# A change to a kernel

A Trainium2 kernel in Tile. Each change is traced through the code before it is run; then its result is given, and at the end why.

## The reference

~~~python
import numpy as np
import jax
import jax.numpy as jnp
def _softmax(x, axis=-1):
    return jax.nn.softmax(x, axis=axis)
def _gelu(x):
    return jax.nn.gelu(x, approximate=True)
def _silu(x):
    return jax.nn.silu(x)
def _sigmoid(x):
    return jax.nn.sigmoid(x)
def _layernorm(x, axis=-1, eps=1e-05):
    m = jnp.mean(x, axis=axis, keepdims=True)
    v = jnp.var(x, axis=axis, keepdims=True)
    return (x - m) / jnp.sqrt(v + eps)
def _scatter_add(tgt, idx, src, axis=0):
    return tgt.at[idx].add(src)
def _segment_sum(src, seg, n):
    return jax.ops.segment_sum(src, seg, n)
kernel_name = 'mk_seq_preln_d1_jaxref_r4_56402a'
def setup_inputs(seed: int=0):
    np.random.seed(seed)
    _w = jnp.asarray
    def _L0_attn_setup():
        import jax, jax.numpy as jnp
        import numpy as np
        EMBED_DIM = 512
        NUM_HEADS = 32
        HEAD_DIM = EMBED_DIM // NUM_HEADS
        BATCH = 2
        SEQ_LEN = 512
        key = jax.random.key(seed)
        ks = jax.random.split(key, 5)
        scale = 1.0 / np.sqrt(EMBED_DIM)
        x = jax.random.normal(ks[0], (BATCH, SEQ_LEN, EMBED_DIM), dtype=jnp.float32)
        Wq = jax.random.normal(ks[1], (EMBED_DIM, EMBED_DIM), dtype=jnp.float32) * scale
        Wk = jax.random.normal(ks[2], (EMBED_DIM, EMBED_DIM), dtype=jnp.float32) * scale
        Wv = jax.random.normal(ks[3], (EMBED_DIM, EMBED_DIM), dtype=jnp.float32) * scale
        Wo = jax.random.normal(ks[4], (EMBED_DIM, EMBED_DIM), dtype=jnp.float32) * scale
        return {'x': x, 'Wq': Wq, 'Wk': Wk, 'Wv': Wv, 'Wo': Wo}
    _L0_attn_in = _L0_attn_setup()
    def _L0_ffn_setup():
        import jax, jax.numpy as jnp
        import numpy as np
        HIDDEN = 512
        INTER = 1376
        LUT_SIZE = 16
        def _ghost_linear(x, idx, lut):
            w = lut[idx]
            return jnp.einsum('bsh,oh->bso', x, w)
        key = jax.random.key(seed)
        k_x, k_lut, k_g, k_u, k_d = jax.random.split(key, 5)
        x = jax.random.normal(k_x, (2, 1024, HIDDEN), dtype=jnp.float32)
        lut = jax.random.normal(k_lut, (LUT_SIZE,), dtype=jnp.float32) * 0.02
        gate_idx = jax.random.randint(k_g, (INTER, HIDDEN), 0, LUT_SIZE, dtype=jnp.int32)
        up_idx = jax.random.randint(k_u, (INTER, HIDDEN), 0, LUT_SIZE, dtype=jnp.int32)
        down_idx = jax.random.randint(k_d, (HIDDEN, INTER), 0, LUT_SIZE, dtype=jnp.int32)
        return {'x': x, 'lut': lut, 'gate_idx': gate_idx, 'up_idx': up_idx, 'down_idx': down_idx}
    _L0_ffn_in = _L0_ffn_setup()
    _d = {'L0_attn_x': _L0_attn_in['x'], 'L0_attn_Wq': _L0_attn_in['Wq'], 'L0_attn_Wk': _L0_attn_in['Wk'], 'L0_attn_Wv': _L0_attn_in['Wv'], 'L0_attn_Wo': _L0_attn_in['Wo'], 'L0_ffn_lut': _L0_ffn_in['lut'], 'L0_ffn_gate_idx': _L0_ffn_in['gate_idx'], 'L0_ffn_up_idx': _L0_ffn_in['up_idx'], 'L0_ffn_down_idx': _L0_ffn_in['down_idx']}
    _x0 = _d['L0_attn_x']
    _d['L0_attn_x'] = jax.random.normal(jax.random.fold_in(jax.random.key(seed), 1), (2, 2048, 512), dtype=_x0.dtype)
    del _x0
    return _d
def reference(L0_attn_x, L0_attn_Wq, L0_attn_Wk, L0_attn_Wv, L0_attn_Wo, L0_ffn_lut, L0_ffn_gate_idx, L0_ffn_up_idx, L0_ffn_down_idx):
    def _L0_attn_ref(x, Wq, Wk, Wv, Wo):
        import jax, jax.numpy as jnp
        import numpy as np
        EMBED_DIM = 512
        NUM_HEADS = 32
        HEAD_DIM = EMBED_DIM // NUM_HEADS
        BATCH = 2
        SEQ_LEN = 512
        q = jnp.einsum('bse,ef->bsf', x, Wq)
        k = jnp.einsum('bse,ef->bsf', x, Wk)
        v = jnp.einsum('bse,ef->bsf', x, Wv)
        qT = jnp.swapaxes(q, 1, 2)
        kT = jnp.swapaxes(k, 1, 2)
        vT = jnp.swapaxes(v, 1, 2)
        attn_scores = jnp.einsum('bes,bfs->bef', qT, kT) / np.sqrt(HEAD_DIM)
        attn_weights = jax.nn.softmax(attn_scores, axis=-1)
        attn_output = jnp.einsum('bef,bfs->bes', attn_weights, vT)
        attn_output = jnp.swapaxes(attn_output, 1, 2)
        return jnp.einsum('bse,ef->bsf', attn_output, Wo)
    def _L0_ffn_ref(x, lut, gate_idx, up_idx, down_idx):
        import jax, jax.numpy as jnp
        import numpy as np
        HIDDEN = 512
        INTER = 1376
        LUT_SIZE = 16
        def _ghost_linear(x, idx, lut):
            w = lut[idx]
            return jnp.einsum('bsh,oh->bso', x, w)
        gate = _ghost_linear(x, gate_idx, lut)
        up = _ghost_linear(x, up_idx, lut)
        h = jax.nn.silu(gate) * up
        return _ghost_linear(h, down_idx, lut)
    x = L0_attn_x
    x = x + _L0_attn_ref(_layernorm(x, axis=-1), L0_attn_Wq, L0_attn_Wk, L0_attn_Wv, L0_attn_Wo)
    x = x + _L0_ffn_ref(_layernorm(x, axis=-1), L0_ffn_lut, L0_ffn_gate_idx, L0_ffn_up_idx, L0_ffn_down_idx)
    return x
_drawn_inputs = setup_inputs
def setup_inputs(seed=0):
    import zlib
    import numpy as np
    out = dict(_drawn_inputs(seed))
    spreads = {}
    factors = {}
    for name, (base, spread) in spreads.items():
        noise = np.random.default_rng([zlib.crc32(name.encode()), seed]).standard_normal(out[name].shape)
        drawn = base * np.exp(spread * noise) if base else spread * noise
        out[name] = jnp.asarray(drawn.astype(out[name].dtype))
    for name, factor in factors.items():
        out[name] = (out[name] * factor).astype(out[name].dtype)
    return out
~~~

## The kernel

This version passes the check below. Parts that the changes do not touch are left out, as marked.

~~~python
# ... lines 1 to 4 stand in the diff
from concourse import mybir
from concourse._compat import with_exitstack
from concourse.masks import make_identity
F32 = mybir.dt.float32
BF16 = mybir.dt.bfloat16
I32 = mybir.dt.int32
I16 = mybir.dt.int16
AF = mybir.ActivationFunctionType
ALU = mybir.AluOpType
AX = mybir.AxisListType
ENG = mybir.EngineType
PSUM = bass.MemoryType.PSUM
DRAM = bass.MemoryType.DRAM
P = 128
H = 256
EPS = 1e-5
QK_SCALE = 0.25
@with_exitstack
def tile_attn_ffn(
    ctx: ExitStack,
    tc: tile.TileContext,
    x: bass.AP,
    wq: bass.AP,
    wk: bass.AP,
    wvT: bass.AP,
    wo: bass.AP,
# ... lines 31 to 35 left out
):
    nc = tc.nc
    B, S, E = x.shape
    KB = E // P
    NLUT = lut.shape[1]
    INTER = down_idx.shape[0]
    J = 4
    CH = J * P
    NCH = B * S // CH
    CPB = S // CH
    NBLK = NCH * J
    NPR = NCH // 2
    FT = [(f, min(P, INTER - f)) for f in range(0, INTER, P)]
    NFT = len(FT)
    NPAIR = NFT // 2
    assert E == 512 and NLUT == 16 and S % CH == 0 and NFT == 2 * NPAIR + 1
    assert B == 2 and NCH == 8
    Q = 32
    xr = x.rearrange("b s e -> (b s) e").rearrange("(c p j) e -> c p j e", p=P, j=J)
    outr = out.rearrange("b s e -> (b s) e").rearrange("(c p j) e -> c p j e", p=P, j=J)
    ctx.enter_context(
        tc.manual_schedule(engines={ENG.PE, ENG.Activation, ENG.DVE, ENG.SP})
    )
    const = ctx.enter_context(tc.tile_pool(name="const", bufs=1))
    small = ctx.enter_context(tc.tile_pool(name="small", bufs=3))
    wdp = ctx.enter_context(tc.tile_pool(name="wdp", bufs=1))
    dram = ctx.enter_context(tc.tile_pool(name="dram", bufs=1, space=DRAM))
    ident = const.tile([P, P], F32, tag="ident", name="ident")
    lut_sb = const.tile([P, NLUT], F32, tag="lut", name="lut_sb")
    lut_x = const.tile([P, NLUT // 2], I32, tag="lutx", name="lut_x")
    eps_sb = const.tile([P, 1], F32, tag="eps", name="eps_sb")
    lut_i = lut_sb.bitcast(I32)
    wd = wdp.tile([P, NFT, E], F32, tag="wd", name="wd")
    x1d = dram.tile([NCH, P, J, E], F32, tag="x1d", name="x1d")
    nd = dram.tile([NCH, J, P, E], F32, tag="nd", name="nd")
    hd = dram.tile([NCH, NFT, P, CH], F32, tag="hd", name="hd")
    keep = tc.alloc_tile_pool(name="keep", bufs=1)
# ... lines 73 to 79 stand in the diff
        nc.vector.tensor_tensor(dest, a, b, ALU.subtract)
    def add(dest, a, b):
        nc.vector.tensor_tensor(dest, a, b, ALU.add)
    class Norm:
        def __init__(self, c, name):
            self.name = f"{name}{c}"
            self.rstd = const.tile([P, J], F32, tag=f"rstd_{self.name}", name=f"rstd_{self.name}")
            self.nmr = const.tile([P, J], F32, tag=f"nmr_{self.name}", name=f"nmr_{self.name}")
            self.minus, self.scale = -1.0, 1.0
        def stats(self, j, block):
            if j == 0:
                self.mv = small.tile([P, J, 2], F32, tag="mv", name=f"mv_{self.name}")
                self.r0 = small.tile([P, J], F32, tag="r0", name=f"r0_{self.name}")
                self.q = small.tile([P, J], F32, tag="q", name=f"q_{self.name}")
            st = small.tile([P, 6], F32, tag="st", name=f"st_{self.name}_{j}")
            nc.vector.bn_stats(st, block)
            nc.vector.bn_aggr(self.mv[:, j, :], st)
        def sums(self, j, total, block):
            if j == 0:
                self.mv = small.tile([P, J, 2], F32, tag="mv", name=f"mv_{self.name}")
                self.r0 = small.tile([P, J], F32, tag="r0", name=f"r0_{self.name}")
                self.q = small.tile([P, J], F32, tag="q", name=f"q_{self.name}")
            mean, var = self.mv[:, j, 0:1], self.mv[:, j, 1:2]
            junk = xnp.tile([P, E], BF16, tag="junk", name=f"junk_{self.name}_{j}", bufs=1)
            nc.scalar.mul(mean, total, -1.0 / E)
            nc.scalar.activation(junk, block, AF.Square, bias=mean, accum_out=var)
            self.minus, self.scale = 1.0, 1.0 / E
        def sqrt(self, a, b):
            nc.scalar.activation(self.r0[:, a:b], self.mv[:, a:b, 1], AF.Sqrt, bias=eps_sb, scale=self.scale)
        def rest(self, a, b):
# ... lines 110 to 113 left out
            nc.vector.reciprocal(r0, r0)
            if self.scale != 1.0:
                nc.vector.tensor_scalar_mul(var, var, self.scale)
            stt(q, var, EPS, r0, ALU.add, ALU.mult)
            stt(q, q, -0.5, r0, ALU.mult, ALU.mult)
            stt(rstd, q, 1.5, r0, ALU.add, ALU.mult)
            stt(nmr, mean, self.minus, rstd, ALU.mult, ALU.mult)
        def normed(self, j, block):
            xn = xnp.tile([P, E], F32, tag="xn", name=f"xn_{self.name}_{j}", bufs=4)
            nc.scalar.activation(
                xn, block, AF.Identity, bias=self.nmr[:, j : j + 1],
                scale=self.rstd[:, j : j + 1],
            )
            return xn
    class Job:
        def __init__(self, name, rows, cols, load, dest, after, gate):
            self.name, self.rows, self.cols = name, rows, cols
            self.load, self.dest, self.after, self.gate = load, dest, after, gate
        def fetch(self, queue=nc.gpsimd):
            self.idx = gub.tile([P, 1024], I32, tag="idx", name=f"idx_{self.name}", bufs=2)[
                : self.rows, : self.cols
            ]
            self.load(queue, self.idx)
        def cast(self):
            self.b3 = self.bits("b3", 2)
            nc.scalar.copy(self.b3, self.idx)
        def bits(self, tag, bufs):
            t = gub.tile([P, 1024], I16, tag=tag, name=f"{tag}_{self.name}", bufs=bufs)
            return t[: self.rows, : self.cols]
        def ops(self):
            rows, f, idx, b3 = self.rows, self.cols / 1024, self.idx, self.b3
            vec = nc.vector
            w = self.dest()
# ... lines 147 to 149 left out
            yield 0.2 + 0.54 * f
            vec.tensor_scalar(idx, idx, 31, 31, ALU.logical_shift_left, ALU.arith_shift_right)
            yield 0.1 + 0.55 * f
            vec.tensor_scalar(b3, b3, 8, None, ALU.bitwise_and)
            yield 0.1 + 0.27 * f
            masks = [None, b1, b2, b3]
            def pick(level, at, dest):
                if level == 1:
                    k = at // 2
                    vec.tensor_scalar(
                        dest.bitcast(I32), idx, lut_x[:rows, k : k + 1],
                        lut_i[:rows, at : at + 1], ALU.bitwise_and, ALU.bitwise_xor,
                    )
                    yield 0.2 + 0.55 * f
                    return
                yield from pick(level - 1, at, dest)
                half = 1 << (level - 1)
                t = gub.tile(
                    [P, 1024], F32, tag="pick", name=f"{self.name}_{level}_{at}", bufs=3
                )[:rows, : self.cols]
                yield from pick(level - 1, at + half, t)
                vec.copy_predicated(dest, masks[level - 1], t)
                yield 0.1 + 1.17 * f
            yield from pick(4, 0, w)
            yield from self.after()
    gu = {}
    passed = [0]
    def gu_job(f):
        f0, rows = FT[f]
        n = KB * rows
        def load(queue, idx):
            queue.dma_start(idx[:, :n], gate_idx[:, KB * f0 : KB * f0 + n])
            queue.dma_start(idx[:, n:], up_idx[:, KB * f0 : KB * f0 + n])
        def dest():
            gu[f] = {
                "w": wgu.tile([P, 2, KB, P], F32, tag="w", name=f"w_{f}"),
                "s": wgu.tile([P, 3, 2, P], F32, tag="s", name=f"s_{f}"),
            }
            flat = gu[f]["w"].rearrange("p g k r -> p (g k r)")[:, : 2 * n]
            gu[f]["flat"] = flat
            return flat
        def after():
            flat = gu[f]["flat"].rearrange("p (g k r) -> p g k r", g=2, k=KB)
            a11, a12 = flat[:, 0, 0:2, :], flat[:, 0, 2:4, :]
            a21, a22 = flat[:, 1, 0:2, :], flat[:, 1, 2:4, :]
            s1, s2, s4 = (gu[f]["s"][:, q, :, :rows] for q in range(3))
            for op, d, u, v in (
                (add, s1, a21, a22), (sub, s2, s1, a11), (sub, a21, a11, a21), (sub, s4, a12, s2)
            ):
                op(d, u, v)
                yield 0.42
            gu[f].update(
                {"11": a11, "12": a12, "S3": a21, "22": a22, "S1": s1, "S2": s2, "S4": s4}
            )
        return Job(f"gu{f}", P, 2 * n, load, dest, after, lambda: f < 2 + passed[0])
    def down_job(i):
        f0, rows = FT[2 * i]
        n = 2 if i < NPAIR else 1
        def load(queue, idx):
            queue.dma_start(
                idx.rearrange("p (o e) -> p o e", o=n),
                down_idx[f0 : f0 + n * rows, :].rearrange("(o p) e -> p o e", o=n),
            )
# ... lines 213 to 221 stand in the diff
                yield None
            if i == 0:
                job.cast()
            for k, cost in enumerate(job.ops()):
                yield cost
                if k == 9 and i + 1 < len(jobs):
                    jobs[i + 1].cast()
            if i + 2 < len(jobs):
                jobs[i + 2].fetch()
    lookup = looked_up()
    owed = [0.0]
    def pump(us):
        owed[0] = min(owed[0] + us, 2 * us + 1.0)
        while owed[0] > 0:
            cost = next(lookup, None)
            if cost is None:
                return
            owed[0] -= cost
    xc = [room(f"x{c}", f"x_{c}") for c in range(NCH)]
    for j in range(J):
        nc.sync.dma_start(xc[0][:, j, :], xr[0][:, j, :])
    nc.sync.dma_start(xc[1], xr[1])
    nc.sync.dma_start(lut_sb, lut.to_broadcast([P, NLUT]))
    for c in range(2, 4):
        nc.sync.dma_start(xc[c], xr[c])
    jobs[0].fetch(nc.sync)
    for c in range(4, NCH):
        nc.sync.dma_start(xc[c], xr[c])
    jobs[1].fetch(nc.sync)
    def load_weight(src, tag, name):
        t = room(tag, name)
        nc.sync.dma_start(t, src.rearrange("(k p) f -> p k f", p=P))
        return t
    nc.gpsimd.memset(eps_sb, EPS)
    make_identity(nc, ident)
    nc.scalar.activation(small.tile([P, 1], F32, tag="warm", name="warm"), eps_sb, AF.Sqrt)
    pps = tc.alloc_tile_pool(name="pps", bufs=1, space=PSUM)
    def bank(name):
        return pps.tile([P, E], F32, tag="ps", name=name, bufs=8)
    ln1 = [Norm(c, "a") for c in range(NCH)]
    ln2 = [Norm(c, "f") for c in range(NCH)]
    gp = {}
    STORED = 4
    def gram(c, j):
        b = c // CPB
        if c % CPB == 0 and j == 0:
            gp[b] = [bank(f"gp_{b}_{i}") for i in range(KB)]
        xn = ln1[c].normed(j, xc[c][:, j, :])
        if c >= STORED:
            nc.sync.dma_start(nd[c, j], xn)
        for i in range(KB):
            nc.tensor.matmul(
# ... lines 274 to 279 stand in the diff
        for i in range(KB):
            nc.scalar.copy(gs[b][:, i, i * P :], gp[b][i][:, i * P :])
    def gram_mirror(b):
        g = gs[b]
        for m in range(1, KB):
            ps = bank(f"gt_{b}_{m}")
            for i in range(m):
                nc.tensor.transpose(
                    ps[:, i * P : (i + 1) * P], g[:, i, m * P : (m + 1) * P], ident
                )
            nc.scalar.copy(g[:, m, : m * P], ps[:, : m * P])
    def stats1(c, *js):
        for j in js:
            ln1[c].stats(j, xc[c][:, j, :])
    stats1(0, 0)
    ln1[0].sqrt(0, 1)
    ln1[0].rest(0, 1)
    stats1(0, 1)
    gram(0, 0)
    ln1[0].sqrt(1, 2)
    stats1(0, 2)
    ln1[0].rest(1, 2)
    gram(0, 1)
    stats1(0, 3)
    ln1[0].sqrt(2, 4)
    ln1[0].rest(2, 4)
    gram(0, 2)
    gram(0, 3)
    for a in range(0, J, 2):
        stats1(1, a, a + 1)
# ... lines 310 to 315 stand in the diff
            if c + 1 < NCH and j < 2:
                for i in (2 * j, 2 * j + 1):
                    ln1[c + 1].stats(i, xc[c + 1][:, i, :])
                if j == 1:
                    ln1[c + 1].sqrt(0, J)
            elif c + 1 < NCH and j == 2:
# ... lines 322 to 327 stand in the diff
                nc.vector.tensor_tensor(
                    lut_x, lut_pairs[:, :, 0], lut_pairs[:, :, 1], ALU.bitwise_xor
                )
            if c == CPB and j == 1:
                gram_out(0)
# ... lines 333 to 419 stand in the diff
        m = m_sb[k // (J * CPB)]
        for i in range(KB):
            nc.tensor.matmul(
                ys[k], nTs[k][:, i, :], m[:, i, :], start=(i == 0), stop=(i == KB - 1)
            )
    def added(k):
        c, j = divmod(k, J)
        total = small.tile([P, 1], F32, tag="total", name=f"total_{k}")
        nc.vector.scalar_tensor_tensor(
            block(k), ys[k], 1.0, block(k), ALU.mult, ALU.add, accum_out=total
        )
        ln2[c].sums(j, total, block(k))
        if j == J - 1:
            ln2[c].sqrt(0, J)
            nc.sync.dma_start(x1d[c], xc[c])
    def f_normed(k):
        xfs[k] = ln2[k // J].normed(k % J, block(k))
    def f_turned(k, bank):
        c, j = k // J, k % J
        if j == 0:
            xb[c] = room(f"x{c - 1}" if c else "a0", f"xb_{c}")
        ps = bank(f"xt_{k}")
        for i in range(KB):
            nc.tensor.transpose(
                ps[:, i * P : (i + 1) * P], xfs[k][:, i * P : (i + 1) * P], ident
            )
        nc.scalar.copy(
            xb[c][:, :, j * P : (j + 1) * P], ps.rearrange("p (k t) -> p k t", k=KB)
        )
    def f_summed(p):
        r = {}
        def half(tag, h):
            if tag not in r:
                r[tag] = halves.get(tag)
                if r[tag] is None:
                    r[tag] = halves[tag] = room(tag, f"xT_{tag}")
            return r[tag][:, 2 * h : 2 * h + 2, :]
        t1, t2, t4 = (half(*at) for at in SUMS_AT[p])
        b11, b21 = xb[2 * p][:, 0:2, :], xb[2 * p][:, 2:4, :]
        b12, b22 = xb[2 * p + 1][:, 0:2, :], xb[2 * p + 1][:, 2:4, :]
        sub(t1, b12, b11)
        sub(t2, b22, t1)
        sub(b12, b22, b12)
        sub(t4, b21, t2)
        xs[p] = {"11": b11, "21": b21, "22": b22, "T3": b12, "T1": t1, "T2": t2, "T4": t4}
    halves = {}
    SUMS_AT = [
        [("a1", 0), ("a1", 1), ("a2", 0)],
        [("a2", 1), ("a3", 0), ("a3", 1)],
        [("sq0", 0), ("sq0", 1), ("sq1", 0)],
        [("sq1", 1), (f"x{NCH - 1}", 0), (f"x{NCH - 1}", 1)],
    ]
    def side(k, bank):
        if 0 <= k - 7 < NBLK:
            f_turned(k - 7, bank)
        if k - 1 < NBLK:
            added(k - 1)
        if k % J == 1 and 0 <= (k - 5) // J < NCH:
            ln2[(k - 5) // J].rest(0, J)
        if 0 <= k - 6 < NBLK:
            f_normed(k - 6)
# ... lines 481 to 503 stand in the diff
        return fps.tile([P, E], F32, tag=tag, name=name, bufs=2)
    def mm(ps, pairs, first):
        for i, (lhsT, rhs) in enumerate(pairs):
            nc.tensor.matmul(
                ps, lhsT, rhs, start=first and i == 0, stop=i == len(pairs) - 1,
                skip_group_check=not first,
            )
    class GateUp:
        def __init__(self, f, p):
            self.f, self.p, self.rows = f, p, FT[f][1]
            self.name = f"{f}_{p}"
        def pairs(self, a, b):
            return [(gu[self.f][a][:, kk, :], xs[self.p][b][:, kk, :]) for kk in range(2)]
        def view(self, tag):
            return psum(tag, f"{tag}_g_{self.name}")[: self.rows, :]
        def temp(self, tag, bufs=1):
            t = ffn.tile([P, CH], F32, tag=tag, name=f"{tag}_{self.name}", bufs=bufs)
            return t[: self.rows, :]
        def store(self, h, c):
            nc.sync.dma_start(hd[c, self.f, : self.rows, :], h)
        def a1(self):
            self.a = self.view("a")
            mm(self.a, self.pairs("11", "11"), True)
            self.p1 = self.temp("p1")
            nc.scalar.copy(self.p1, self.a)
        def c1(self):
            self.c = self.view("c")
            mm(self.c, self.pairs("S3", "T3"), True)
            self.p7 = self.temp("p7")
            nc.scalar.copy(self.p7, self.c)
        def a2(self):
            mm(self.a, self.pairs("S2", "T2"), False)
            self.u2 = self.temp("u2")
            nc.scalar.copy(self.u2, self.a)
        def c2(self):
            mm(self.c, self.pairs("22", "T4"), False)
            self.c21 = self.temp("c21")
            add(self.c21, self.c, self.u2)
        def b(self):
            b = self.view("b")
            mm(b, self.pairs("12", "21"), True)
            self.h0 = self.temp("h0", 2)
            add(self.h0, b, self.p1)
            nc.scalar.activation(self.h0, self.h0, AF.Silu)
        def a3(self):
            mm(self.a, self.pairs("S1", "T1"), False)
            self.c22 = self.temp("c22")
            add(self.c22, self.a, self.p7)
            nc.vector.tensor_tensor(self.h0, self.h0, self.c21, ALU.mult)
            self.store(self.h0, 2 * self.p)
        def a4(self):
            mm(self.a, self.pairs("S4", "22"), False)
            self.h1 = self.temp("h1", 2)
            nc.scalar.activation(self.h1, self.a, AF.Silu)
        def end(self):
            nc.vector.tensor_tensor(self.h1, self.h1, self.c22, ALU.mult)
            self.store(self.h1, 2 * self.p + 1)
    class Line:
        def __init__(self, between):
            self.last, self.between = None, between
        def run(self, u):
            u.a1()
            self.between()
            u.c1()
            self.between()
            last, self.last = self.last, u
            if last is not None:
                last.a4()
                self.between()
            u.a2()
            self.between()
            u.c2()
            if last is not None:
                last.end()
            self.between()
            u.b()
            self.between()
            u.a3()
            self.between()
        def flush(self):
            self.last.a4()
            self.last.end()
            self.last = None
    todo = []
    def between():
# ... lines 589 to 595 stand in the diff
        side(k, tr)
        if k == NBLK + 1:
            f_summed(2)
    todo += [lambda k=k: drained(k) for k in range(NBLK, NBLK + 7)]
    todo.append(lambda: f_summed(3))
    wd_ops = []
    hps = {}
    def down_sums(pool):
        ops = []
        for i in range(NPAIR):
            t = pool.tile([P, 3, H], F32, tag=f"t{i}", name=f"dT_{i}")
            t1, t2, t4 = (t[:, q, :] for q in range(3))
            b11, b12 = wd[:, 2 * i, :H], wd[:, 2 * i, H:]
            b21, b22 = wd[:, 2 * i + 1, :H], wd[:, 2 * i + 1, H:]
            wd_ops.append(
                {"11": b11, "T3": b12, "21": b21, "22": b22, "T1": t1, "T2": t2, "T4": t4}
            )
            ops += [
                lambda v=(t1, b12, b11): sub(*v), lambda v=(t2, b22, t1): sub(*v),
                lambda v=(b12, b22, b12): sub(*v), lambda v=(t4, b21, t2): sub(*v),
            ]
        return ops
    class Hidden:
        ROOMS = [("a0", "x0", "a1"), ("a2", "a3", "x3")]
        def __init__(self, c):
            self.c = c
            self.tiles = []
            for i in range(NPAIR):
                h = hps[c % 2].tile([P, 2, CH], F32, tag=f"h{i}", name=f"h_{c}_{i}")
                nc.sync.dma_start(h, hd[c, 2 * i : 2 * i + 2].rearrange("o p t -> p o t"))
                self.tiles.append(h)
        def rest_of(self):
            c, rows = self.c, FT[NFT - 1][1]
            self.hr = hps[c % 2].tile([P, CH], F32, tag="hr", name=f"hr_{c}")[:rows]
            nc.sync.dma_start(self.hr, hd[c, NFT - 1, :rows, :])
        def sums(self):
            c, rows = self.c, FT[NFT - 1][1]
            places = []
            for tag in self.ROOMS[c % 2]:
                t = room(tag, f"hs_{c}_{tag}").rearrange("p j (q h) -> p (j q) h", h=H)
                places += [t[:, 0:3, :], t[:, 3:6, :]]
            self.pairs, ops = [], []
            for h, s in zip(self.tiles, places):
                a11, a21 = h[:, 0, :H], h[:, 0, H:]
                a12, a22 = h[:, 1, :H], h[:, 1, H:]
                s1, s2, s4 = (s[:, q, :] for q in range(3))
                self.pairs.append(
                    {"11": a11, "12": a12, "S3": a21, "22": a22, "S1": s1, "S2": s2, "S4": s4}
                )
                ops += [
                    lambda v=(s1, a21, a22): add(*v), lambda v=(s2, s1, a11): sub(*v),
                    lambda v=(a21, a11, a21): sub(*v), lambda v=(s4, a12, s2): sub(*v),
                ]
            h, s = self.hr, places[NPAIR][:rows, 0, :]
            self.rest = {"1": h[:, :H], "2": h[:, H:], "12": s}
            ops.append(lambda v=(s, h[:, :H], h[:, H:]): sub(*v))
            return ops
    class Down:
        def __init__(self, h, jj):
            self.h, self.c, self.jj, self.name = h, h.c, jj, f"{h.c}_{jj}"
            self.r = []
            if h.c % 2 == 0 and jj == 0:
                for q in range(2):
                    rows_in[q] = room(f"x{1 + q}", f"r_{h.c}_{q}")
            for i, j in enumerate((jj, 2 + jj)):
                t = rows_in[h.c % 2][:, 2 * jj + i, :]
                nc.sync.dma_start(t, x1d[h.c][:, j, :])
                self.r.append(t)
        def at(self, a):
            return a[:, self.jj * P : (self.jj + 1) * P]
        def pairs(self, a, b):
            return [(self.at(self.h.pairs[i][a]), wd_ops[i][b]) for i in range(NPAIR)]
        def rest(self, a, b):
            rows = FT[NFT - 1][1]
            w = wd[:rows, NFT - 1, :]
            return [(self.at(self.h.rest[a]), w[:, :H] if b == "1" else w[:, H:])]
        def view(self, tag):
            return psum(tag, f"{tag}_d_{self.name}")[:, :H]
        def temp(self, tag):
            return dtp.tile([P, H], F32, tag="dt", name=f"{tag}_d_{self.name}")
        def onto(self, r, e, v):
            q = self.r[r][:, e * H : (e + 1) * H]
            add(q, q, v)
        def a1(self):
            self.a = self.view("a")
            mm(self.a, self.pairs("11", "11"), True)
            p1 = self.temp("p1")
            nc.scalar.copy(p1, self.a)
            self.onto(0, 0, p1)
        def c1(self):
            self.cc = self.view("c")
            mm(self.cc, self.pairs("S3", "T3"), True)
            p7 = self.temp("p7")
            nc.scalar.copy(p7, self.cc)
            self.onto(1, 1, p7)
        def a2(self):
            mm(self.a, self.pairs("S2", "T2"), False)
            u2 = self.temp("u2")
            nc.scalar.copy(u2, self.a)
            self.onto(1, 0, u2)
        def c2(self):
            mm(self.cc, self.pairs("22", "T4") + self.rest("2", "1"), False)
            self.onto(1, 0, self.cc)
        def b(self):
            b = self.view("b")
            mm(b, self.pairs("12", "21") + self.rest("1", "1"), True)
            self.onto(0, 0, b)
        def a3(self):
            mm(self.a, self.pairs("S1", "T1") + self.rest("2", "2"), False)
# ... lines 705 to 710 left out
        def end(self):
            pass
# ... lines 713 to 718 left out
    for f in range(NFT):
        while "S4" not in gu[f]:
            next(lookup)
        if f == NFT - 1:
# ... lines 723 to 725 left out
            for name in ("hp0", "dT"):
                hps[name] = tc.alloc_tile_pool(
                    name=name, bufs=1, side="right", reuse_waits="tile"
# ... lines 729 to 744 left out
    for c in range(NCH):
        nxt = None
        for jj in range(2):
            if c == 0 and jj == 0:
# ... lines 749 to 751 left out
                hps[1] = tc.alloc_tile_pool(name="hp1", bufs=1, reuse_waits="tile")
                dtp = tc.alloc_tile_pool(name="dt", bufs=6, reuse_waits="tile")
# ... lines 754 to 778 left out
    return np.ascontiguousarray(np.concatenate(blocks, axis=1))
# ... lines 780 to 810 left out
~~~

## The check

Each version is built for the chip and then run in the instruction-level simulator with its race detector on. The run must end, and the outputs must be finite and agree with the reference within bounds. A version can fail by a data race, a semaphore race, a deadlock, NaN or inf, wrong values, a read of memory that it has not written, or a refusal by the build. The simulator fills memory that was never written with NaN and refuses most reads of bytes that still belong to an earlier tile. Tile gives a tile its slot at its first write; tiles of one tag take their slots in the order in which the code first writes them, while other ready work may be reordered; a deadlock over slots is found when the kernel is built. The race detector takes semaphore waits and drains, with what follows from them, as order. Queue order serves between TensorE's matmuls and transposes, except in the row-tile case below; on another engine it does not order a compute instruction's write after an earlier compute instruction's read, whatever the distance. It also counts as data races, when nothing orders them, two engines on one PSUM bank and 32-partition quadrant, reads included; two matmuls from different row tiles of one tiling mode into one bank and quadrant; and two Pool instructions in which different Q7 cores both read or both write the same 16 partitions, the cores being counted from each operand's start partition. A wait on an engine's compute instruction covers its earlier compute instructions. Most reads of SBUF or PSUM bytes last written under another tensor's name are refused, padding included.

## Change 1, to the kernel above

~~~diff
--- before.py
+++ after.py
@@ -1,4 +1,3 @@
-import itertools
 from contextlib import ExitStack
 import concourse.bass as bass
 import concourse.tile as tile
@@ -73,7 +72,7 @@
     def room(tag, name):
         return keep.tile([P, J, E], F32, tag=tag, name=name)
     wgu = tc.alloc_tile_pool(name="wgu", bufs=2)
-    nlp = tc.alloc_tile_pool(name="nlp", bufs=1)
+    sums = tc.alloc_tile_pool(name="sums", bufs=10)
     gub = tc.alloc_tile_pool(name="gub", bufs=1, side="right")
     xnp = tc.alloc_tile_pool(name="xnp", bufs=1, side="right")
     def sub(dest, a, b):
@@ -213,9 +212,9 @@
         def dest():
             return wd[:rows, 2 * i : 2 * i + n, :].rearrange("p o e -> p (o e)")
         return Job(f"wd{i}", rows, n * E, load, dest, lambda: iter(()), lambda: True)
-    jobs = [gu_job(0), gu_job(1)]
-    jobs += [down_job(i) for i in range(NPAIR + 1)]
-    jobs += [gu_job(f) for f in range(2, NFT)]
+    jobs = [gu_job(0), gu_job(1)] + [down_job(i) for i in range(NPAIR - 1)]
+    jobs += [gu_job(2), gu_job(3), down_job(NPAIR - 1), gu_job(4), gu_job(5), down_job(NPAIR)]
+    jobs += [gu_job(f) for f in range(6, NFT)]
     def looked_up():
         for i, job in enumerate(jobs):
             while not job.gate():
@@ -274,6 +273,38 @@
                 gp[b][i][:, i * P :], xn[:, i * P : (i + 1) * P], xn[:, i * P :],
                 start=c % CPB == 0 and j == 0, stop=c % CPB == CPB - 1 and j == J - 1,
             )
+    class Operand(dict):
+        def __init__(self, name, todo):
+            self.name, self.todo = name, [lambda op=op: op() for op in todo]
+        def new(self, tag):
+            self[tag] = sums.tile([P, 2, H], F32, tag="e", name=f"{tag}_{self.name}")
+            return self[tag]
+    def left(t, name, order=("S2", "S4", "S1")):
+        a11, a21 = t[:, 0:2, :H], t[:, 0:2, H:]
+        a12, a22 = t[:, 2:4, :H], t[:, 2:4, H:]
+        def s3():
+            for tag in order:
+                o.new(tag)
+            sub(a21, a11, a21)
+            o.update({"11": a11, "12": a12, "22": a22, "S3": a21})
+        o = Operand(name, [
+            s3, lambda: sub(o["S2"], a22, a21), lambda: sub(o["S4"], a12, o["S2"]),
+            lambda: add(o["S1"], o["S2"], a11),
+        ])
+        return o
+    def right(t, name, order=("T2", "T4", "T1")):
+        b11, b12 = t[:, 0:2, :H], t[:, 0:2, H:]
+        b21, b22 = t[:, 2:4, :H], t[:, 2:4, H:]
+        def t3():
+            for tag in order:
+                o.new(tag)
+            sub(b12, b22, b12)
+            o.update({"11": b11, "21": b21, "22": b22, "T3": b12})
+        o = Operand(name, [
+            t3, lambda: add(o["T2"], b12, b11), lambda: sub(o["T4"], b21, o["T2"]),
+            lambda: sub(o["T1"], b22, o["T2"]),
+        ])
+        return o
     gs = {}
     def gram_out(b):
         gs[b] = room(f"sq{b}", f"g_{b}")
@@ -310,6 +341,7 @@
         ln1[1].sqrt(a, a + 2)
         ln1[1].rest(a, a + 2)
     lut_pairs = lut_i.rearrange("p (k two) -> p k two", two=2)
+    ahead = []
     for c in range(1, NCH):
         for j in range(J):
             gram(c, j)
@@ -322,6 +354,10 @@
                 pump(0.6)
                 ln1[c + 1].rest(0, J)
                 pump(0.6)
+            elif ahead:
+                for op in ahead[:4]:
+                    op()
+                del ahead[:4]
             else:
                 pump(1.9)
             if c == 1 and j == 2:
@@ -333,87 +369,146 @@
             if c == CPB + 1 and j == 3:
                 wk_sb = load_weight(wk, "a0", "wk_sb")
                 wq_sb = load_weight(wq, "a1", "wq_sb")
+                wk_ops = right(wk_sb, "wk")
+                ahead += wk_ops.todo
             if c == CPB and j == 3:
                 gram_mirror(0)
-    def product(lhsT, rhs, name, by_slots=False):
-        for m in range(KB):
-            ps = bank(f"{name}_ps_{m}")
-            for k in range(KB):
-                cols = lhsT[:, k, m * P : (m + 1) * P]
-                if by_slots:
-                    cols = lhsT[:, k, :].rearrange("p (c m) -> p m c", m=KB)[:, m, :]
-                nc.tensor.matmul(
-                    ps, cols, rhs[:, k, :],
-                    start=(k == 0), stop=(k == KB - 1),
+                g_ops = [left(gs[0], "g_0")]
+                ahead += g_ops[0].todo
+    class Square:
+        def __init__(self, a, b, dest, name):
+            self.a, self.b, self.name = a, b, name
+            self.c11, self.c12 = dest[:, 0:2, :H], dest[:, 0:2, H:]
+            self.c21, self.c22 = dest[:, 2:4, :H], dest[:, 2:4, H:]
+        def mm(self, ps, a, b, first):
+            for m in range(2):
+                for k in range(2):
+                    nc.tensor.matmul(
+                        ps[:, m, :], self.a[a][:, k, m * P : (m + 1) * P], self.b[b][:, k, :],
+                        start=first and m == k == 0, stop=k == 1,
+                        skip_group_check=not (first and m == 0),
+                    )
+        def view(self, tag):
+            return bank(f"{tag}_{self.name}").rearrange("p (m h) -> p m h", m=2)
+        def stages(self):
+            u = self.view("ea")
+            self.mm(u, "11", "11", True)
+            nc.scalar.copy(self.c11, u)
+            yield
+            v = self.view("ec")
+            self.mm(v, "S3", "T3", True)
+            nc.scalar.copy(self.c22, v)
+            yield
+            self.mm(u, "S2", "T2", False)
+            nc.scalar.copy(self.c21, u)
+            yield
+            self.mm(v, "22", "T4", False)
+            add(self.c21, v, self.c21)
+            yield
+            self.mm(u, "S1", "T1", False)
+            add(self.c22, u, self.c22)
+            yield
+            w = self.view("eb")
+            self.mm(w, "12", "21", True)
+            add(self.c11, w, self.c11)
+            yield
+            self.mm(u, "S4", "22", False)
+            nc.scalar.copy(self.c12, u)
+            yield
+    def square(a, b, dest, name, beside):
+        for i, _ in enumerate(Square(a, b, dest, name).stages()):
+            for op in beside.get(i, ()):
+                op()
+            pump(0.6)
+    to_store = iter([divmod(k, J) for k in range(STORED * J)])
+    def n_stored():
+        c, j = next(to_store)
+        nc.sync.dma_start(nd[c, j], ln1[c].normed(j, xc[c][:, j, :]))
+    class Softmax:
+        def __init__(self, a, name):
+            self.a, self.name = a, name
+            def cols(tag):
+                return small.tile([P, KB], F32, tag=tag, name=f"{tag}_{name}")
+            self.mx, self.nb, self.sum, self.inv = (cols(t) for t in ("mx", "nb", "sum", "inv"))
+        def exp(self, h):
+            r = slice(2 * h, 2 * h + 2)
+            nc.vector.reduce_max(self.mx[:, r], self.a[:, r, :], axis=AX.X)
+            nc.vector.tensor_scalar_mul(self.nb[:, r], self.mx[:, r], -QK_SCALE)
+            for m in range(2 * h, 2 * h + 2):
+                nc.scalar.activation(
+                    self.a[:, m, :], self.a[:, m, :], AF.Exp, bias=self.nb[:, m : m + 1],
+                    scale=QK_SCALE, accum_out=self.sum[:, m : m + 1],
                 )
-            yield m, ps
-    def product_to(dest, lhsT, rhs, name, at=lambda m: None, by_slots=False):
-        for m, ps in product(lhsT, rhs, name, by_slots):
-            nc.scalar.copy(dest[:, m, :], ps)
-            pump(3.1)
-            at(m)
-        return dest
+        def end(self, h):
+            r = slice(2 * h, 2 * h + 2)
+            nc.vector.reciprocal(self.inv[:, r], self.sum[:, r])
+            for m in range(2 * h, 2 * h + 2):
+                nc.scalar.activation(
+                    self.a[:, m, :], self.a[:, m, :], AF.Copy, scale=self.inv[:, m : m + 1]
+                )
     gram_out(1)
-    to_store = iter([divmod(k, J) for k in range(STORED * J)])
-    def n_stored(n=1):
-        for c, j in itertools.islice(to_store, n):
-            nc.sync.dma_start(nd[c, j], ln1[c].normed(j, xc[c][:, j, :]))
-    p1 = [
-        product_to(
-            room("a2", "p1_0"), gs[0], wk_sb, "p1_0",
-            lambda m: gram_mirror(1) if m == 1 else n_stored(),
-        ),
-        product_to(room("a3", "p1_1"), gs[1], wk_sb, "p1_1", lambda m: n_stored(1 + m % 2)),
-    ]
+    g = [g_ops[0], left(gs[1], "g_1")]
+    wq_ops = left(wq_sb, "wq", ("S2", "S1", "S4"))
+    p1 = [room(f"a{2 + b}", f"p1_{b}") for b in range(B)]
+    p1_ops = [right(p1[b], f"p1_{b}") for b in range(B)]
+    assert not ahead
+    square(g[0], wk_ops, p1[0], "p1_0", {
+        1: [lambda: gram_mirror(1)], 2: [n_stored], 3: [n_stored], 4: g[1].todo[:2], 5: g[1].todo[2:],
+        6: [n_stored],
+    })
+    square(g[1], wk_ops, p1[1], "p1_1", {
+        0: [n_stored], 1: [n_stored], 2: wq_ops.todo[:2], 3: wq_ops.todo[2:],
+        4: [*p1_ops[0].todo[:2], n_stored], 5: p1_ops[0].todo[2:], 6: [n_stored],
+    })
     wo_sb = load_weight(wo, "a0", "wo_sb")
-    att, last = [], None
-    def softmax_end(a, m, sums, name):
-        inv = small.tile([P, 1], F32, tag="inv", name=f"inv_{name}")
-        nc.vector.reciprocal(inv, sums)
-        nc.scalar.activation(a[:, m, :], a[:, m, :], AF.Copy, scale=inv)
-    for b in range(B):
-        a = room(f"sq{b}", f"a_{b}")
-        for m, ps in product(wq_sb, p1[b], f"s_{b}"):
-            pump(2.2)
-            mx = small.tile([P, 1], F32, tag="mx", name=f"mx_{b}_{m}")
-            nc.vector.reduce_max(mx, ps, axis=AX.X)
-            nb = small.tile([P, 1], F32, tag="nb", name=f"nb_{b}_{m}")
-            nc.vector.tensor_scalar_mul(nb, mx, -QK_SCALE)
-            if last is not None:
-                softmax_end(*last)
-            sums = small.tile([P, 1], F32, tag="sums", name=f"sums_{b}_{m}")
-            nc.scalar.activation(
-                a[:, m, :], ps, AF.Exp, bias=nb, scale=QK_SCALE, accum_out=sums
+    wo_ops = right(wo_sb, "wo")
+    att = [room(f"sq{b}", f"a_{b}") for b in range(B)]
+    soft = [Softmax(att[b], f"{b}") for b in range(B)]
+    att_ops = [left(att[b], f"att_{b}", ("S1", "S2", "S4")) for b in range(B)]
+    square(wq_ops, p1_ops[0], att[0], "s_0", {
+        0: [n_stored], 1: [n_stored], 2: [*p1_ops[1].todo[:2], n_stored],
+        3: [*p1_ops[1].todo[2:], n_stored], 4: [lambda: soft[0].exp(1)],
+        5: [lambda: soft[0].end(1)], 6: [n_stored],
+    })
+    square(wq_ops, p1_ops[1], att[1], "s_1", {
+        0: [lambda: soft[0].exp(0)], 1: [lambda: soft[0].end(0)], 2: [n_stored],
+        3: [*wo_ops.todo[:2], n_stored], 4: [*wo_ops.todo[2:], lambda: soft[1].exp(1)],
+        5: [*att_ops[0].todo[:2], lambda: soft[1].end(1)], 6: att_ops[0].todo[2:],
+    })
+    wvT_sb = room("a1", "wvT_sb")
+    for k in range(KB):
+        for i in range(KB):
+            nc.sync.dma_start(
+                wvT_sb[:, k, :].rearrange("p (m c) -> p m c", m=KB)[:, :, i * Q : (i + 1) * Q],
+                wvT[k * P : (k + 1) * P, i * P : (i + 1) * P].rearrange("p (m a) -> p m a", a=Q),
             )
-            last = a, m, sums, f"{b}_{m}"
-            n_stored()
-        att.append(a)
-    pump(0.8)
-    softmax_end(*last)
-    wvT_sb = load_weight(wvT, "a1", "wvT_sb")
-    t1 = [
-        product_to(room(f"a{2 + b}", f"t1_{b}"), att[b], wo_sb, f"t1_{b}") for b in range(B)
-    ]
-    m_sb, nls, nTs, ys, xfs = [], {}, {}, {}, {}
+    wv_ops = left(wvT_sb, "wv", ("S2", "S1", "S4"))
+    t1 = [room(f"a{2 + b}", f"t1_{b}") for b in range(B)]
+    t1_ops = [right(t1[b], f"t1_{b}", ("T1", "T2", "T4")) for b in range(B)]
+    square(att_ops[0], wo_ops, t1[0], "t1_0", {
+        0: [lambda: soft[1].exp(0)], 1: [lambda: soft[1].end(0)], 2: att_ops[1].todo[:2],
+        3: att_ops[1].todo[2:], 4: [n_stored], 5: [n_stored],
+    })
+    square(att_ops[1], wo_ops, t1[1], "t1_1", {
+        3: wv_ops.todo[:2], 4: [*wv_ops.todo[2:], t1_ops[0].todo[0]], 5: t1_ops[0].todo[1:],
+    })
+    nls, nTs, ys, xfs = {}, {}, {}, {}
     xb, xs = {}, {}
     def block(k):
         return xc[k // J][:, k % J, :]
-    def n_load(h):
-        if h < NBLK // 2:
-            c, j = divmod(2 * h, J)
-            nls[h] = nlp.tile([P, 2 * (P // Q), P], F32, tag="nl", name=f"nl_{h}", bufs=2)
-            rows = nd[c, j : j + 2].rearrange("j (t b) e -> b (j t) e", b=Q)
+    def n_load(k):
+        if k < NBLK:
+            c, j = divmod(k, J)
+            nls[k] = sums.tile([P, P // Q, P], F32, tag="e", name=f"nl_{k}")
+            rows = nd[c, j].rearrange("(t b) e -> b t e", b=Q)
             for i in range(KB):
-                nc.sync.dma_start(nls[h][i * Q : (i + 1) * Q], rows[:, :, i * P : (i + 1) * P])
+                nc.sync.dma_start(nls[k][i * Q : (i + 1) * Q], rows[:, :, i * P : (i + 1) * P])
     def n_turned(k):
         if k < NBLK:
-            n = P // Q
-            nTs[k] = nlp.tile([P, KB, P], F32, tag="nT", name=f"nT_{k}", bufs=4)
+            nTs[k] = sums.tile([P, KB, P], F32, tag="e", name=f"nT_{k}")
             nc.vector.transpose(
                 nTs[k].rearrange("p m (t b) -> p m t b", b=Q),
-                nls[k // 2][:, n * (k % 2) : n * (k % 2) + n, :].rearrange(
-                    "p t (a m) -> p m t a", a=Q
-                ),
+                nls[k].rearrange("p t (m a) -> p m t a", a=Q),
             )
     def y_product(k):
         ys[k] = bank(f"y_{k}")
@@ -481,23 +576,21 @@
         done = (k - 12) // J
         if k % J == 0 and done in (1, 3):
             f_summed(done // 2)
-    n_load(0)
-    n_load(1)
-    m_sb.append(product_to(room("sq0", "m_0"), wvT_sb, t1[0], "m_0", by_slots=True))
-    m_sb.append(product_to(room("sq1", "m_1"), wvT_sb, t1[1], "m_1", by_slots=True))
-    n_turned(0)
-    n_turned(1)
-    n_load(2)
+    m_sb = [room(f"sq{b}", f"m_{b}") for b in range(B)]
+    square(wv_ops, t1_ops[0], m_sb[0], "m_0", {2: t1_ops[1].todo[:2], 3: t1_ops[1].todo[2:]})
+    square(wv_ops, t1_ops[1], m_sb[1], "m_1", {
+        0: [lambda: n_load(0)], 3: [lambda: n_turned(0), lambda: n_load(1)],
+        6: [lambda: n_turned(1), lambda: n_load(2), lambda: n_load(3)],
+    })
     for k in range(NBLK):
         n_turned(k + 2)
-        if k % 2:
-            n_load((k + 1) // 2 + 2)
+        n_load(k + 4)
         y_product(k)
         if k >= 1:
             side(k, bank)
-        pump(0.3)
+        pump(1.0)
     pps.release()
-    nlp.release()
+    sums.release()
     ffn = tc.alloc_tile_pool(name="ffn", bufs=1, reuse_waits="tile")
     fps = tc.alloc_tile_pool(name="fps", bufs=1, space=PSUM, reuse_waits="tile")
     def psum(tag, name):
@@ -589,7 +682,7 @@
         if todo:
             todo.pop(0)()
         else:
-            pump(0.8)
+            pump(0.9)
     def tr(name):
         return psum("tr", name)
     def drained(k):
~~~

### Trace

1. Hunks in order.
 - `import itertools` goes.
 - Pool `nlp` (16 KiB) becomes `sums`, 10 buffers.
 - `jobs` is reordered.
 - New `Operand`, `left`, `right`: in-place S3/T3 plus three `[P, 2, H]` tiles of tag `e`.
 - `ahead` runs operand sums inside the gram loop.
 - `Square` replaces `product`, two 256-column halves per PSUM bank.
 - `Softmax` works in SBUF on row pairs.
 - `wvT_sb` is loaded permuted by 16 DMAs.
 - `n_load`/`n_turned` work per block in tag `e`.
 - `m_sb` is built by squares, and pump amounts change.

2. Algebra. `left` gives S3=A11-A21, S2=A22-S3, S4=A12-S2, S1=S2+A11=A21+A22. `right` gives T3=B22-B12, T2=T3+B11, T4=B21-T2, T1=B22-T2=B12-B11. For lhsT storage, A12 (rows 1, K block 2) is `t[:, 2:4, :H]`, as printed. `stages`: u=P1, v=P7, u+=P6 (U2), v+=A22·T4, c21=v+U2, u+=P5, c22=u+P7, c11=P1+A12·B21, u+=S4·B22 → c12. All four quadrants match Winograd's form.

3. PSUM bits. Does the m=1 half add to stale data? `start=first and m == k == 0` fires once per new bank. The Trainium skill's PSUM page says that clears the bits of the whole 2 KiB bank over the written quadrants; M=128 covers all four. The m=1, k=0 matmul then overwrites columns 256-511 and k=1 adds. The second half carries `skip_group_check=True`, and later stages add onto set bits. u is read by ScalarE or DVE between stages; Tile orders those by bank. Each DVE `add` has one PSUM input. Closed.

4. Operand readiness.
 - g0's four sums are appended at c=4, j=3 (after that trip's `elif`) and run at c=5, j=3. wk's are appended there and run at c=6, j=3, so `assert not ahead` holds.
 - g1 runs at p1_0 stages 4 and 5, after `gram_mirror(1)` at 1. wq runs at p1_1 stages 2, 3; p1_0 at 4, 5; p1_1's at s_0 2, 3.
 - wo runs at s_1 3, 4; att_0 at s_1 5, 6; att_1 at t1_0 2, 3; wv at t1_1 3, 4; t1_0 at t1_1 4, 5; t1_1 at m_0 2, 3.
 Each set is complete before its square begins, and each matrix altered in place is read afterwards only through its operand names.

5. Softmax. `soft[0].exp(1)` follows s_0 stage 4; rows 2:4 are c21 (done at 3) and c22 (done at 4). `exp(0)` follows s_1 stage 0, when c11 and c12 of s_0 are complete. att_0's sums at s_1 stage 5 follow `end(1)` and `end(0)`. soft[1] runs exp(1) at s_1 stage 4 and exp(0) at t1_0 stage 0, with both ends before t1_0 stage 2. Closed.

6. Slots of `e`. Number tiles by first write: g0 1-3, wk 4-6, g1 7-9, wq 10-12, p1_0 13-15, p1_1 16-18, wo 19-21, att_0 22-24, att_1 25-27, wv 28-30, t1_0 31-33, t1_1 34-36, nl0 37, nT0 38, nl1 39.
 - Peak live is 9 or fewer: at tile 9, S4 of g0, wk and g1 make at most 7.
 - Even with strict rotation: tile 21 takes 11 (wq's S4, read at s_1 stage 6). That PE stage needs u free after stage 4's add, which DVE issues before writing tile 21, so no cycle.
 - Tile 39 takes 29 (wv's S4, read at m_1 stage 6). Its DMA waits on PE, and PE there waits for nothing from that DMA.
 - Loop: nT(k+2) takes nT(k-3), read by y(k-3); nl(k+4) takes nl(k-1), already turned. k=0 writes nT2, nl4; k=15 nT17, nl19; k=29 writes nT31 only.
 No deadlock over `e`.

7. Keep rooms. att on `sq0/sq1` follows the last reads of gs in p1_1. wo on `a0` follows wk. wvT on `a1` follows wq's s_1. t1 on `a2/a3` follows p1. m on `sq0/sq1` follows att. All new `room` calls stand after those reads.

8. Permutation. `nls[k][32i+b, t, m*32+a]` holds token 32t+b, feature 128i+32m+a. The transpose puts it at partition 32i+a, slot m, column 32t+b. The `wvT_sb` DMAs place column 128i+32m+a at 128m+32i+a, so row block m of M has the same features on the same partitions. The 16 DMAs cover the tile; every `e` tile, nl included (four 32-partition DMAs), is wholly written. Closed.

9. `n_stored`. Calls: p1_0 3, p1_1 4, s_0 5, s_1 2, t1_0 2: 16, equal to `STORED * J`. `next` is never exhausted, and all stand before `n_load(0)`.

10. Jobs. Does `gu[f]` exist when `while "S4" not in gu[f]` reads it? A full gu job costs about 18.3, a full wd job about 16.7 (its opening lines are left out). Pumps before the FFN total about 22 (gram) + 8·7·0.6=33.6 + 32 = 88: gu0, gu1, wd0, wd1, wd2 and the start of wd3. f=0 adds about 17 after the `todo` pops. Each later f has 28 calls of 0.9, 25.2. f=0 ends wd3 and f=1 does gu2. f=2 does gu3 and some of wd4. f=3 ends wd4 and starts gu4. f=5 ends wd5 and starts gu6. The keys exist in time with some margin. Where `passed` rises is left out, but that line is unchanged. wd5 precedes gu6, so `wd` is complete before the down sums.

11. Space, in bytes per partition.
 - keep 14·8192=114688; wgu 14336; wd 22528; sums 10·2048=20480.
 - xnp 1024+8192=9216; gub idx 8192, pick 12288, b3 4096, b1 and b2 4096 if single-buffered (their lines are left out).
 - const 512+64+32+32+32·32=1664; small 10 tags·3·32=960.
 The sum is 212544 against about 208 KiB, a few hundred bytes spare. The limit is the skill's SBUF page's approximate figure, and b1/b2 are an assumption, so this remains the uncertain point. `ffn` needs 18 KiB where `sums` gave back 20.

12. Banks of tag `ps`. p1_0 has ea, ec, gt 1-3 and eb, six of eight, after gp[1] was evacuated. `mx`, `nb`, `sum`, `inv` hold two tiles each of three slots. Closed. Uses of `itertools` in left-out lines cannot be seen.

13. Weighing. No fault follows from the printed lines. The riskiest new access is the shared tag `e`, closed by the rotation of step 6 and by `n_turned(k + 2)` preceding `n_load(k + 4)`. The residual risk is a build refusal for space. The forecast is a pass.

Verdict before the run: it passes the check (chance of passing: 82 in 100).

### Result

The version passed the check. It also gave the right result on a Trainium2 chip.

## Why change 1 passed

A near version produced NaN or inf:

~~~text
NonfiniteError: nd_74 has 16384 nan elements, 100%
~~~

From that version to this one:

~~~diff
--- before.py
+++ after.py
@@ -454,5 +454,5 @@
     assert not ahead
     square(g[0], wk_ops, p1[0], "p1_0", {
-        1: [lambda: gram_mirror(1)], 3: [n_stored], 4: g[1].todo[:2], 5: g[1].todo[2:],
+        1: [lambda: gram_mirror(1)], 2: [n_stored], 3: [n_stored], 4: g[1].todo[:2], 5: g[1].todo[2:],
         6: [n_stored],
     })
~~~

The easiest break was the count of deferred stores. Blocks with `c >= STORED` are stored inside `gram`; the other `STORED * J` = 16 are stored one per `n_stored` call, each taking one `next(to_store)`. Nothing ties the call count to 16: it is spread over the schedules of five squares.

This version has 3 calls in p1_0, 4 in p1_1, 5 in s_0, 2 in s_1 and 2 in t1_0: 16. The entry `2: [n_stored]` in p1_0 supplies one of them. Without it there are 15, and the iterator's last item, `divmod(15, 4)` = (3, 3), is never written to `nd`.

`n_load(15)` then reads `nd[3, 3]`. Each of its four DMAs reads 32 x 4 x 128 = 16384 elements, the size in "nd_74 has 16384 nan elements, 100%". That fits a DMA whose whole source was never written; the message does not print the indices, so block (3, 3) is likely rather than named. The rule that unwritten memory is filled with NaN comes from the stated check; the count comes from the code.

The old kernel drained the same iterator with `n_stored(n)` in other places, so the rewrite had to recount. With all 16 stored before `n_load(0)`, every load finds written rows. The run also gave the right result on a chip.

The trace in hindsight. The forecast was right. Step 9 decided it: its count of 3 + 4 + 5 + 2 + 2 = 16 is the property that the near version broke.

Step 6, "nT(k+2) takes nT(k-3)" and "nl(k+4) takes nl(k-1)": under its own rotation this holds only from k=5 to k=28. At k=29, nT31 is tile 100 and takes 90, nl27. At k=3, nT5 is tile 49 and takes 39, nl1; nl7 is tile 50 and takes 40, nT1. No cycle follows.

Step 10, "with some margin", holds for the key `gu[f]`, which `dest()` creates when a job starts: by its own figures gu2 starts in f=1. It ends in f=1 too, on the 25.2 supplied there.

Steps 10 and 11 leaned on left-out lines. The pass settles the space doubt, the slot deadlock and the `itertools` doubt.

To carry over. When a change spreads the draws from an iterator of deferred stores over several schedules, count the calls against its length and check that all come before the first load, since a missing draw leaves its last block unwritten.
